# A change to a kernel

A Trainium2 kernel in raw Bass. Each change is traced through the code before it is run; then its result is given, and at the end why.

## The inputs

From the reference program:

~~~python
kernel_name = 'mk_recurrent_d1_jaxref_r4_f577cb'
_drawn_inputs = setup_inputs
def setup_inputs(seed: int=0):
    np.random.seed(seed)
    _w = jnp.asarray
    def _L0_attn_setup():
        import jax, jax.numpy as jnp
        import numpy as np
        NUM_HEADS = 16
        key = jax.random.key(seed)
        ks = jax.random.split(key, 5)
        B, S, H = (2, 512, 256)
        scale = 0.02
        return {'x': jax.random.normal(ks[0], (B, S, H), dtype=jnp.float32), 'w_qkv': jax.random.normal(ks[1], (H, 3 * H), dtype=jnp.float32) * scale, 'b_qkv': jax.random.normal(ks[2], (3 * H,), dtype=jnp.float32) * scale, 'w_out': jax.random.normal(ks[3], (H, H), dtype=jnp.float32) * scale, 'b_out': jax.random.normal(ks[4], (H,), dtype=jnp.float32) * scale}
    _L0_attn_in = _L0_attn_setup()
    def _L0_ffn_setup():
        import jax, jax.numpy as jnp
        import numpy as np
        import math
        D_IN = 256
        FEATURES = (1024, 1024, 256)
        BATCH, SEQ = (8, 512)
        def _conn_dense(kernel_bool, x):
            w = jnp.where(kernel_bool, jnp.float32(1.0), jnp.float32(-1.0))
            return x @ w
        key = jax.random.key(seed)
        kx, kk0, kk1, kk2 = jax.random.split(key, 4)
        x = jax.random.normal(kx, (BATCH, SEQ, D_IN), dtype=jnp.float32)
        k0 = jax.random.randint(kk0, (2 * D_IN, FEATURES[0]), 0, 2).astype(jnp.bool_)
        k1 = jax.random.randint(kk1, (FEATURES[0], FEATURES[1]), 0, 2).astype(jnp.bool_)
        k2 = jax.random.randint(kk2, (FEATURES[1], FEATURES[2]), 0, 2).astype(jnp.bool_)
        s0 = jnp.asarray(1.0 / math.sqrt(2 * D_IN), dtype=jnp.float32)
        s1 = jnp.asarray(1.0 / math.sqrt(FEATURES[0]), dtype=jnp.float32)
        s2 = jnp.asarray(1.0 / math.sqrt(FEATURES[1]), dtype=jnp.float32)
        return {'x': x, 'k0': k0, 'k1': k1, 'k2': k2, 's0': s0, 's1': s1, 's2': s2}
    _L0_ffn_in = _L0_ffn_setup()
    _d = {'L0_attn_x': _L0_attn_in['x'], 'L0_attn_w_qkv': _L0_attn_in['w_qkv'], 'L0_attn_b_qkv': _L0_attn_in['b_qkv'], 'L0_attn_w_out': _L0_attn_in['w_out'], 'L0_attn_b_out': _L0_attn_in['b_out'], 'L0_ffn_k0': _L0_ffn_in['k0'], 'L0_ffn_k1': _L0_ffn_in['k1'], 'L0_ffn_k2': _L0_ffn_in['k2'], 'L0_ffn_s0': _L0_ffn_in['s0'], 'L0_ffn_s1': _L0_ffn_in['s1'], 'L0_ffn_s2': _L0_ffn_in['s2']}
    _x0 = _d['L0_attn_x']
    _d['L0_attn_x'] = jax.random.normal(jax.random.fold_in(jax.random.key(seed), 1), (4, 2048, 256), dtype=_x0.dtype)
    del _x0
    return _d
def setup_inputs(seed=0):
    import zlib
    import numpy as np
    out = dict(_drawn_inputs(seed))
    spreads = {}
    factors = {'L0_attn_w_qkv': 6.412,
     'L0_attn_b_qkv': 6.394,
     'L0_attn_w_out': 4.859,
     'L0_attn_b_out': 5.461}
    for name, (base, spread) in spreads.items():
        noise = np.random.default_rng([zlib.crc32(name.encode()), seed]).standard_normal(out[name].shape)
        drawn = base * np.exp(spread * noise) if base else spread * noise
        out[name] = jnp.asarray(drawn.astype(out[name].dtype))
    for name, factor in factors.items():
        out[name] = (out[name] * factor).astype(out[name].dtype)
    return out
~~~

## The kernel

This version passes the check below. Parts that the changes do not touch are left out, as marked.

~~~python
from contextlib import ExitStack
import numpy as np
import concourse.bass as bass
from concourse import mybir
F32 = mybir.dt.float32
F32R = mybir.dt.float32r
U8 = mybir.dt.uint8
ALU = mybir.AluOpType
ACT = mybir.ActivationFunctionType
AX_X = mybir.AxisListType.X
P = 128
B, S, H = 4, 2048, 256
HEADS, HD = 16, 16
EPS = 1e-5
F0 = 1024
CHUNK = 512
TT = CHUNK // P
NCHUNK = B * S // CHUNK
CPB = S // CHUNK
KH = H // P
KF = F0 // P
GH = 4
NG = HEADS // GH
GROUPS = B * NG
GW = GH * HD
VW = 32
DMA = 16
HI, LO = 0, 1
SPLIT = 2
Q_PARTS = (HI, HI, LO)
K_PARTS = (HI, LO, HI)
PARTS = len(Q_PARTS)
DEPTH = HD * PARTS
DEPTH_MAX = DEPTH + SPLIT
HALF = P // 2
HALVES = 2
PAIRS = GH // HALVES
PIECE = 256
PIECES = B * S // PIECE
PPC = CHUNK // PIECE
# ... lines 41 to 46 stand in the diff
    def __init__(self, nc):
        self.qk = nc.dram_tensor("qk_parts", [2, B, CPB, H, SPLIT, CHUNK], F32, kind="Internal").ap()
        self.v = nc.dram_tensor("v_plain", [NCHUNK, P, TT, H], F32, kind="Internal").ap()
        self.xT = nc.dram_tensor("xn_T", [NCHUNK, P, KH, CHUNK], F32, kind="Internal").ap()
        self.gate = nc.dram_tensor("gate", [NCHUNK, P, TT, H], F32, kind="Internal").ap()
        self.oT = nc.dram_tensor("heads_T", [NCHUNK, H, CHUNK], F32, kind="Internal").ap()
        self.sums = nc.dram_tensor("sums", [NCHUNK, HEADS, CHUNK], F32, kind="Internal").ap()
        self.inv = nc.dram_tensor("inv_sums", [NCHUNK, HEADS, CHUNK], F32, kind="Internal").ap()
class Kept:
    def __init__(self, nc, ctx):
        def sb(name, shape, dt=F32):
            return ctx.enter_context(nc.sbuf_tensor("k_" + name, shape, dt))
        self.identity = sb("identity", [P, P])
        self.mask = sb("mask", [P, CHUNK])
        self.w0 = sb("w0", [P, KH, F0], F32R)
        self.w1 = sb("w1", [P, KF, F0], F32R)
        self.w2 = sb("w2", [P, KF, H], F32R)
        self.sign = sb("sign", [P, 2])
# ... lines 65 to 72 stand in the diff
            return ctx.enter_context(nc.sbuf_tensor("a_" + name, shape, dt))
        def pb(name, shape):
            return ctx.enter_context(nc.psum_tensor("a_" + name, shape, F32))
        def sem(name):
            return ctx.enter_context(nc.semaphore("a_" + name))
# ... lines 78 to 83 left out
        negative = sb("negative", [P, 2])
# ... lines 85 to 91 stand in the diff
        var = sb("var", [P, TT])
        std = sb("std", [P, TT])
        inv = sb("inv", [P, TT])
        newton = sb("newton", [P, TT])
        rstd = sb("rstd", [P, TT])
        xT = [sb(f"xT{n}", [P, KH, CHUNK]) for n in range(2)]
        xT_hi = [sb(f"xT_hi{n}", [P, KH, CHUNK], F32R) for n in range(2)]
        xT_lo = [sb(f"xT_lo{n}", [P, KH, CHUNK], F32R) for n in range(2)]
        qk_parts = [sb(f"qk_parts{n}", [P, 2 * KH, SPLIT, CHUNK], F32R) for n in range(2)]
        v_out = [sb(f"v_out{n}", [P, TT, H]) for n in range(2)]
        qk_ps = pb("qk_ps", [P, 2 * KH, CHUNK])
        v_ps = pb("v_ps", [P, VU, 2, H])
        turned = pb("turned", [P, KH, CHUNK])
        consts = sem("consts")
        scales_loaded, biases_loaded = sem("scales_loaded"), sem("biases_loaded")
        wqkv_loaded = sem("wqkv_loaded")
# ... lines 108 to 114 stand in the diff
        waited = sem("waited")
        ln_stat, ln_aggr, ln_step = sem("ln_stat"), sem("ln_aggr"), sem("ln_step")
        var_ready, std_ready = sem("var_ready"), sem("std_ready")
# ... lines 118 to 124 stand in the diff
        qk_stored = [sem(f"qk_stored{n}") for n in range(2)]
        v_stored = [sem(f"v_stored{n}") for n in range(2)]
        xT_stored = [sem(f"xT_stored{n}") for n in range(2)]
# ... lines 128 to 143 stand in the diff
            load_x(1, 1)
            sp.dma_start(k0s[:], k0.rearrange("(a k p) f -> p (a k) f", a=2, p=P)
                         .rearrange("p (a k) f -> p a k f", a=2)).then_inc(k0_loaded, DMA)
# ... lines 147 to 155 stand in the diff
            def chunk(i, half, par, left):
                b, c = i // CPB, i % CPB
# ... lines 158 to 175 stand in the diff
                sp.wait_ge(xT_stored[par], (NCHUNK // 2 + 1) * DMA)
        @block.gpsimd
        def _(pool):
            pool.memset(kept.identity[:], 0.0).then_inc(consts, 1)
# ... lines 180 to 205 stand in the diff
            pool.wait_ge(blank, K_SLOTS + CPB + 1)
            pool.memset(kept.vst[:, :, :, :, HD:HD + 1], 1.0).then_inc(blank, 1)
            pool.affine_select(out=kept.mask[:, 0:P], in_=kept.mask[:, 0:P], pattern=[[1, P]], compare_op=ALU.is_ge,
                               fill=-3.0e38, base=0, channel_multiplier=-1).then_inc(blank, 1)
        @block.tensor
# ... lines 211 to 216 stand in the diff
                                          kept.identity[:])
                    mm.then_inc(turned_ready, 1)
            products = [(k, w, part) for k in range(KH)
                        for w, part in ((wqkv_hi, xT_hi), (wqkv_hi, xT_lo), (wqkv_lo, xT_hi))]
            def chunk(i, half, par, left):
                pe.wait_ge(xT_low, (i + 1) * KH)
                for m in range(2 * KH):
                    pe.wait_ge(qk_low, i * 2 * KH + m + 1)
                    for n, (k, w, part) in enumerate(products):
                        mm = pe.matmul(qk_ps[:, m], w[:, k, m * P:(m + 1) * P], part[par][:, k, :],
                                       start=(n == 0), stop=(n == len(products) - 1))
                    mm.then_inc(qk_ready, 1)
                if left:
                    turn(i + 1, 1 - par)
                for u in range(VU):
                    pe.wait_ge(v_done, i * VU + u + 1)
                    for t in range(2):
                        at = (2 * u + t) * P
                        for n, (k, w, part) in enumerate(products):
                            mm = pe.matmul(v_ps[:, u, t], part[par][:, k, at:at + P], w[:, k, 2 * H:3 * H],
                                           start=(n == 0), stop=(n == len(products) - 1))
                    mm.then_inc(v_ready, 1)
# ... lines 239 to 245 stand in the diff
            act.dma_start(scales[:, 1:2], s1.partition_broadcast(P)).then_inc(scales_loaded, DMA)
            act.dma_start(scales[:, 2:3], s2.partition_broadcast(P)).then_inc(scales_loaded, DMA)
            with nc.allow_non_contiguous_dma(reason="one bias per partition"):
                act.dma_start(bqk[:], b_qkv[0:2 * H].rearrange("(k p) -> p k", p=P)).then_inc(biases_loaded, DMA)
            for par in range(2):
                act.sem_inc(qk_stored[par], QK_STORES * DMA)
                act.sem_inc(v_stored[par], DMA)
                act.sem_inc(xT_stored[par], DMA)
# ... lines 254 to 265 stand in the diff
                    act.wait_ge(qk_ready, i * 2 * KH + m + 1)
                    act.activation(qk_parts[par][:, m, HI, :], qk_ps[:, m], ACT.Identity,
                                   bias=bqk[:, m:m + 1]).then_inc(qk_high, 1)
# ... lines 269 to 287 stand in the diff
            def statistics(j, half, par, tokens):
                if tokens[0] == 0:
                    dve.wait_ge(x_loaded[par], (half + 1) * DMA)
# ... lines 291 to 321 left out
            def chunk(i, half, par, left):
                def low(m):
                    dve.wait_ge(qk_high, i * 2 * KH + m + 1)
                    dve.scalar_tensor_tensor(qk_parts[par][:, m, LO, :], qk_ps[:, m], bqk[:, m:m + 1],
                                             qk_parts[par][:, m, HI, :].bitcast(F32), ALU.add, ALU.subtract
                                             ).then_inc(qk_low, 1)
                ahead = left > 1
                low(0)
                if ahead:
                    statistics(i + 2, half + 1, par, (0, 1))
                low(1)
                if ahead:
                    statistics(i + 2, half + 1, par, (2, 3))
                low(2)
                if ahead:
                    variance(i + 2)
                low(3)
                if ahead:
                    deviation(i + 2)
                if left:
# ... lines 342 to 347 stand in the diff
                if j == 1:
                    split_x(0, 0)
# ... lines 350 to 363 left out
            dve.tensor_tensor(kept.gate_scale[:, 2:3], kept.gate_scale[:, 0:1], kept.gate_scale[:, 1:2],
                              ALU.mult).then_inc(signs, 1)
            dve.wait_ge(signs, 5)
            dve.tensor_scalar(kept.gate_scale[:, 2:3], kept.gate_scale[:, 2:3], scales[:, 2:3], 4.0, ALU.mult,
# ... lines 368 to 374 stand in the diff
SIG_PARTS = 8
PV_LAG, M_LEAD = 2, 21
LEAD, CATCH_UP = 14, 40
# ... lines 378 to 391 left out
STEPS = len(main_steps())
# ... lines 393 to 399 left out
def attention_events():
    steps, units = main_steps(), max_units()
    out = []
    for n in range(GROUPS):
        base = n * STEPS
        for s, (c, kb, cols, start, stop) in enumerate(steps):
# ... lines 406 to 414 left out
        for u, (pair, ib, kc, k0) in enumerate(units):
# ... lines 416 to 421 left out
        for at, c, what in ((-32, 3, "load_q"), (-31, 3, "load_k"), (-26, 2, "load_q"), (-25, 2, "load_k"),
                            (-14, 1, "load_q"), (-4, 1, "load_k"), (0, 0, "load_q"), (1, 0, "load_k"),
# ... lines 424 to 429 stand in the diff
def pieces_in_order():
    per = PPC * CPB
    last = [PPC * c + k for c in reversed(range(NCHUNK - CPB, NCHUNK)) for k in range(PPC)]
    return list(range(PIECES - per)) + last
def network_events():
# ... lines 435 to 437 left out
    for k in range(PIECES):
        if k == 0:
            spans += [("L0", 0, q, 0, 8) for q in range(USES)]
        spans += [("L1", k, q, lo, hi) for q in range(USES) for lo, hi in ((0, 11), (11, 22), (22, 32))]
# ... lines 442 to 448 stand in the diff
        t, place = places[at * len(places) // len(spans)]
# ... lines 450 to 454 left out
        if end:
            use += 1
            if kind == "L2":
                for part in range(SIG_PARTS):
                    out.append((t + 2 + part // 2, 0.3 + 2 * (part % 2), "recip", k, part))
                out.append((t + 2 + SIG_PARTS // 2, 0.6, "gate", k))
            else:
# ... lines 462 to 488 stand in the diff
    return [(what, *args) for _, _, what, *args in sorted(events, key=lambda e: e[:2])]
def banks_of(order):
    out = {}
    last = {}
    free = {"exp": list(S_POOL), "ring": list(D_POOL), "f": list(F_POOL)}
# ... lines 494 to 500 stand in the diff
            bank = free[kind].pop(0)
# ... lines 502 to 506 left out
def attend_and_combine(nc, x, b_qkv, w_out, b_out, out, scratch, kept):
# ... lines 508 to 513 left out
    banks = banks_of(order)
# ... lines 515 to 517 left out
    NROWS = HALVES * PAIRS * TT
    with ExitStack() as ctx:
        def sb(name, shape, dt=F32):
            return ctx.enter_context(nc.sbuf_tensor("b_" + name, shape, dt))
        def pb(name, shape):
# ... lines 523 to 537 stand in the diff
        u0_hi = sb("u0_hi", [P, KF, PIECE], F32R)
        u0_lo = sb("u0_lo", [P, KF, PIECE], F32R)
# ... lines 540 to 544 left out
        wo = sb("wo", [P, KH, H])
        bo = sb("bo", [P, H])
        bv = sb("bv", [P, KH])
        gate = sb("gate", [P, TT, H])
        xs = sb("xs", [P, TT, H])
        heads_T = sb("heads_T", [P, KH, CHUNK])
# ... lines 551 to 562 stand in the diff
        exp_done = sem("exp_done")
        masked = sem("masked")
        pv_done = sem("pv_done")
        out_done = sem("out_done")
        ring_ready, ring_read = sem("ring_ready"), sem("ring_read")
        neg_done = sem("neg_done")
        max_high = sem("max_high")
        max_rows = sem("max_rows")
# ... lines 571 to 584 stand in the diff
        sig_added, sig_done = sem("sig_added"), sem("sig_done")
        gate_done, gate_stored = sem("gate_done"), sem("gate_stored")
        block = ctx.enter_context(nc.Block())
        x_t, out_t = (a.rearrange("b s h -> (b s) h") for a in (x, out))
        def chunk_of(c):
            return CPB - 1 - c
        def f_bank(use):
            return ps[:, banks["F", use][0]].rearrange("p (t n) -> p t n", t=FPU)
        @block.sync
# ... lines 594 to 621 stand in the diff
                        sp.wait_ge(v_placed, (g - 1) * CPB + chunk_of(c) + 1)
                    b, gg = g // NG, g % NG
# ... lines 624 to 635 left out
                elif what == "M":
                    uses += HALVES
                elif what == "fold_bias":
# ... lines 639 to 644 stand in the diff
                        row = gg * GW + h * HD
                        sp.dma_start(scratch.oT[b * CPB + c, row:row + HD, :], sums_T[h * VW:h * VW + HD, :]
                                     ).then_inc(o_stored[c], DMA)
                    sp.dma_start(scratch.sums[b * CPB + c, gg * GH:(gg + 1) * GH, :], sums_T[HD::VW, :]
                                 ).then_inc(o_stored[c], DMA)
                elif what == "fetch":
                    e, i = arg
                    if e > 0:
                        sp.wait_ge(y_stored, e * DMA)
                    sp.wait_ge(gate_stored, (max(pieces.index(PPC * i + k) for k in range(PPC)) + 1) * DMA)
                    sp.dma_start(gate[:], scratch.gate[i]).then_inc(fetched, DMA)
# ... lines 656 to 682 stand in the diff
                    k, = arg
# ... lines 684 to 694 left out
                elif what == "load_bias":
                    sp.dma_start(wo[:], w_out.rearrange("(k p) f -> p k f", p=P)).then_inc(weights, DMA)
                    sp.dma_start(bo[:], b_out.partition_broadcast(P)).then_inc(weights, DMA)
# ... lines 698 to 707 stand in the diff
                if what == "mask":
# ... lines 709 to 752 left out
                elif what == "bias":
# ... lines 754 to 757 left out
                    pool.tensor_tensor(gated_bias[:, rows], gate[:, rows], bo[:].unsqueeze(1).to_broadcast([P, FPU, H]),
                                       ALU.mult).then_inc(gated, 1)
                    pool.wait_ge(gated, 2 * e + half + 1)
# ... lines 761 to 772 stand in the diff
                    pe.wait_ge(exp_done, count)
                elif reader == "ring":
                    pe.wait_ge(ring_read, count)
                elif reader == "f":
                    pe.wait_ge(f_read, count)
                return ps[:, bank]
            for place, (what, *arg) in enumerate(order):
# ... lines 780 to 790 left out
                elif what == "M":
# ... lines 792 to 798 left out
                    for j in range(HALVES):
                        rows = slice(j * HALF, j * HALF + DEPTH)
                        pe.matmul(outs[j], qst[rows, c, pair, i * P:(i + 1) * P],
                                  kst[rows, k_slot(kc, g % 2), pair, k1:CHUNK], start=True, stop=True
                                  ).then_inc(ring_ready, 1)
# ... lines 804 to 809 stand in the diff
                    g, s = arg
                    c, kb, cols, start, stop = steps[s]
# ... lines 812 to 853 left out
                elif what == "project":
                    e, i, half = arg
                    dst = claimed((place, 0)).rearrange("p (t h) -> p t h", h=H)
                    pe.wait_ge(scaled, KH * (e + 1))
# ... lines 858 to 866 stand in the diff
                if what == "S":
                    g, s, pair = arg
# ... lines 869 to 902 left out
        def _(dve):
# ... lines 904 to 910 left out
            for place, (what, *arg) in enumerate(order):
# ... lines 912 to 944 left out
                elif what == "fold_bias":
                    dve.wait_ge(weights, 3 * DMA)
                    dve.tensor_tensor(bo[:], filled((place, 0))[:, 0:H], bo[:], ALU.add).then_inc(ring_read, 1)
                    dve.wait_ge(ring_read, uses)
# ... lines 949 to 964 stand in the diff
        kept = Kept(nc, ctx)
# ... lines 966 to 986 left out
~~~

## The check

Each version is built for the chip and then run in the instruction-level simulator with its race detector on. The run must end, and the outputs must be finite and agree with the reference within bounds. A version can fail by a data race, a semaphore race, a deadlock, NaN or inf, wrong values, a read of memory that it has not written, or a refusal by the build. The simulator fills memory that was never written with NaN and refuses most reads of bytes that still belong to an earlier tile. The race detector takes semaphore waits and drains, with what follows from them, as order. Queue order serves between TensorE's matmuls and transposes, except in the row-tile case below; on another engine it does not order a compute instruction's write after an earlier compute instruction's read, whatever the distance. It also counts as data races, when nothing orders them, two engines on one PSUM bank and 32-partition quadrant, reads included; two matmuls from different row tiles of one tiling mode into one bank and quadrant; and two Pool instructions in which different Q7 cores both read or both write the same 16 partitions, the cores being counted from each operand's start partition. A wait on an engine's compute instruction covers its earlier compute instructions. Most reads of SBUF or PSUM bytes last written under another tensor's name are refused, padding included.

## Change 1, to the kernel above

~~~diff
--- before.py
+++ after.py
@@ -41,6 +41,7 @@
 FPU = 2
 USES = KF // FPU
 K_SLOTS = CPB + 2
+LOADED_EARLY = (3, 2)
 def k_slot(kc, par):
     return kc if kc < 2 else 2 * kc - 2 + par
 class Scratch:
@@ -65,8 +66,22 @@
         self.gate_scale = sb("gate_scale", [P, 4])
         self.kst = sb("kst", [P, K_SLOTS, PAIRS, CHUNK], F32R)
         self.vst = sb("vst", [P, CPB, TT, GH, VW])
+        self.qst = sb("qst", [P, CPB, PAIRS, CHUNK], F32R)
+        self.xf = sb("xf", [P, KH, PIECE])
+        self.q_loaded = [ctx.enter_context(nc.semaphore(f"k_q_loaded{c}")) for c in range(CPB)]
+        self.k_loaded = [ctx.enter_context(nc.semaphore(f"k_k_loaded{c}")) for c in range(CPB)]
+        self.x_loaded = ctx.enter_context(nc.semaphore("k_x_loaded"))
+def load_parts(sp, scratch, w, dst, parts, g, c, done):
+    b, gg = g // NG, g % NG
+    for r, part in enumerate(parts):
+        src = scratch.qk[w, b, c, gg * GW:(gg + 1) * GW, part]
+        src = src.rearrange("(p j d) n -> j d p n", j=HALVES, d=HD)
+        for j in range(HALVES):
+            row = j * HALF + r * HD
+            sp.dma_start(dst[row:row + HD].bitcast(F32), src[j]).then_inc(done, DMA)
 def normalise_and_project(nc, x, w_qkv, b_qkv, k0, k1, k2, s0, s1, s2, scratch, kept):
     LN_STEPS = 3
+    FIRST_LOADS = 2
     VU = TT // 2
     with ExitStack() as ctx:
         def sb(name, shape, dt=F32):
@@ -85,7 +100,7 @@
         k0s = sb("k0s", [P, 2, KH, F0], U8)
         k1s = sb("k1s", [P, KF, F0], U8)
         k2s = sb("k2s", [P, KF, H], U8)
-        w0_parts = sb("w0_parts", [P, 2, KH, F0], F32R)
+        minus_one = sb("minus_one", [P, 1])
         xs = [sb(f"xs{n}", [P, TT, H]) for n in range(2)]
         stats = sb("stats", [P, TT, 6])
         mean_var = sb("mean_var", [P, TT, 2])
@@ -108,7 +123,7 @@
         wqkv_split = sem("wqkv_split")
         k0_loaded, k1_loaded, k2_loaded = sem("k0_loaded"), sem("k1_loaded"), sem("k2_loaded")
         signs = sem("signs")
-        w0_step = sem("w0_step")
+        w0_first = sem("w0_first")
         w_ready = sem("w_ready")
         blank = sem("blank")
         x_loaded = [sem(f"x_loaded{n}") for n in range(2)]
@@ -118,7 +133,7 @@
         rstd_ready = sem("rstd_ready")
         xn_ready = sem("xn_ready")
         turned_ready = sem("turned_ready")
-        xT_high, xT_low = sem("xT_high"), sem("xT_low")
+        xT_high, xT_low, xT_copied = sem("xT_high"), sem("xT_low"), sem("xT_copied")
         qk_ready, v_ready = sem("qk_ready"), sem("v_ready")
         qk_high, qk_low = sem("qk_high"), sem("qk_low")
         v_done = sem("v_done")
@@ -128,16 +143,13 @@
         QK_STORES = 2 * KH
         block = ctx.enter_context(nc.Block())
         x_t = x.rearrange("b s h -> (b s) h")
-        def over_chunks(engine, chunk):
-            with engine.Fori(0, NCHUNK // 2 - 2) as pair:
-                for par in range(2):
-                    chunk(2 * pair + par, pair, par, 3)
-            for i in range(NCHUNK - 4, NCHUNK):
+        def over_chunks(chunk):
+            for i in range(NCHUNK):
                 chunk(i, i // 2, i % 2, NCHUNK - 1 - i)
         @block.sync
         def _(sp):
             def load_x(j, par):
-                src = x_t[bass.ds(j * CHUNK, CHUNK), :].rearrange("(t p) h -> p t h", p=P)
+                src = x_t[j * CHUNK:(j + 1) * CHUNK, :].rearrange("(t p) h -> p t h", p=P)
                 sp.dma_start(xs[par][:], src).then_inc(x_loaded[par], DMA)
             load_x(0, 0)
             sp.dma_start(wqkv[:], w_qkv.rearrange("(k p) f -> p k f", p=P)).then_inc(wqkv_loaded, DMA)
@@ -147,9 +159,8 @@
             sp.dma_start(k1s[:], k1.rearrange("(k p) f -> p k f", p=P)).then_inc(k1_loaded, DMA)
             sp.dma_start(k2s[:], k2.rearrange("(k p) f -> p k f", p=P)).then_inc(k2_loaded, DMA)
             def store_xT(j, par):
-                sp.wait_ge(xT_high, (j + 1) * KH)
-                sp.dma_start(scratch.xT[bass.ds(j, 1)].rearrange("o p k n -> p (o k) n"),
-                             xT[par][:]).then_inc(xT_stored[par], DMA)
+                sp.wait_ge(xT_copied, (j + 1) * KH)
+                sp.dma_start(scratch.xT[j], xT[par][:]).then_inc(xT_stored[par], DMA)
             sp.wait_ge(turned_ready, KH)
             load_x(2, 0)
             store_xT(0, 0)
@@ -158,18 +169,25 @@
                 for k in range(2 * KH):
                     w, ft = k // KH, k % KH
                     sp.wait_ge(qk_low, (i + 1) * 2 * KH + k + 1)
-                    dst = scratch.qk[w, bass.ds(b, 1), bass.ds(c, 1), ft * P:(ft + 1) * P]
-                    sp.dma_start(dst.rearrange("o q p s n -> p (o q s) n"),
-                                 qk_parts[par][:, k].bitcast(F32)).then_inc(qk_stored[par], DMA)
+                    dst = scratch.qk[w, b, c, ft * P:(ft + 1) * P]
+                    sp.dma_start(dst, qk_parts[par][:, k].bitcast(F32)).then_inc(qk_stored[par], DMA)
                 if left > 2:
                     sp.wait_ge(turned_ready, (i + 2) * KH)
                     load_x(i + 3, 1 - par)
+                if left == FIRST_LOADS:
+                    sp.wait_ge(xT_stored[0], 2 * DMA)
+                    sp.dma_start(kept.xf[:], scratch.xT[0, :, :, 0:PIECE]).then_inc(kept.x_loaded, DMA)
+                    for n in range(2):
+                        sp.wait_ge(qk_stored[n], 3 * QK_STORES * DMA)
+                    sp.wait_ge(blank, K_SLOTS)
+                    for c in LOADED_EARLY:
+                        load_parts(sp, scratch, 1, kept.kst[:, k_slot(c, 0)], K_PARTS, 0, c, kept.k_loaded[c])
+                        load_parts(sp, scratch, 0, kept.qst[:, c], Q_PARTS, 0, c, kept.q_loaded[c])
+                sp.wait_ge(v_done, (i + 2) * VU)
+                sp.dma_start(scratch.v[i], v_out[par][:]).then_inc(v_stored[par], DMA)
                 if left:
                     store_xT(i + 1, 1 - par)
-                sp.wait_ge(v_done, (i + 2) * VU)
-                sp.dma_start(scratch.v[bass.ds(i, 1)].rearrange("o p t h -> p (o t) h"),
-                             v_out[par][:]).then_inc(v_stored[par], DMA)
-            over_chunks(nc.sync, chunk)
+            over_chunks(chunk)
             for par in range(2):
                 sp.wait_ge(qk_stored[par], (NCHUNK // 2 + 1) * QK_STORES * DMA)
                 sp.wait_ge(v_stored[par], (NCHUNK // 2 + 1) * DMA)
@@ -180,26 +198,10 @@
             pool.wait_ge(consts, 1)
             pool.affine_select(out=kept.identity[:], in_=kept.identity[:], pattern=[[-1, P]],
                                compare_op=ALU.not_equal, fill=1.0, base=0, channel_multiplier=1).then_inc(consts, 1)
-            pool.wait_ge(xT_low, KH)
-            pool.wait_ge(k0_loaded, DMA)
-            for k in range(KH):
-                for a in range(2):
-                    pool.tensor_scalar(w0_parts[:, a, k], k0s[:, a, k], 2.0, 0.0, ALU.mult, ALU.add).then_inc(w0_step, 1)
-            pool.wait_ge(w0_step, 2 * KH)
-            for k in range(KH):
-                for half in range(2):
-                    cols = slice(half * F0 // 2, (half + 1) * F0 // 2)
-                    pool.tensor_tensor(kept.w0[:, k, cols], w0_parts[:, 0, k, cols].bitcast(F32),
-                                       w0_parts[:, 1, k, cols].bitcast(F32), ALU.subtract).then_inc(w_ready, 1)
-            pool.wait_ge(k1_loaded, DMA)
-            for k in range(KF):
-                pool.tensor_scalar(kept.w1[:, k, :], k1s[:, k, :], 2.0, -1.0, ALU.mult, ALU.add).then_inc(w_ready, 1)
-            pool.wait_ge(k2_loaded, DMA)
-            for k in range(0, KF, 4):
-                pool.tensor_scalar(kept.w2[:, k:k + 4, :], k2s[:, k:k + 4, :], 2.0, -1.0, ALU.mult, ALU.add
-                                   ).then_inc(w_ready, 1)
+            pool.memset(minus_one[:], -1.0).then_inc(consts, 1)
             for slot in range(K_SLOTS):
                 pool.memset(kept.kst[:, slot].bitcast(F32), 1.0).then_inc(blank, 1)
+            pool.wait_ge(xT_low, KH)
             for c in range(CPB):
                 pool.memset(kept.vst[:, c], 0.0).then_inc(blank, 1)
             pool.memset(kept.mask[:], 0.0).then_inc(blank, 1)
@@ -211,6 +213,8 @@
         def _(pe):
             def turn(j, par):
                 pe.wait_ge(xn_ready, (j + 1) * TT)
+                if j > 0:
+                    pe.wait_ge(xT_copied, j * KH)
                 for ft in range(KH):
                     for t in range(TT):
                         mm = pe.transpose(turned[:, ft, t * P:(t + 1) * P], xs[par][:, t, ft * P:(ft + 1) * P],
@@ -239,7 +243,7 @@
             pe.wait_ge(consts, 2)
             turn(0, 0)
             pe.wait_ge(wqkv_split, 2)
-            over_chunks(nc.tensor, chunk)
+            over_chunks(chunk)
         @block.scalar
         def _(act):
             act.dma_start(scales[:, 0:1], s0.partition_broadcast(P)).then_inc(scales_loaded, DMA)
@@ -254,12 +258,28 @@
             def std_of(j):
                 act.wait_ge(var_ready, j + 1)
                 act.activation(std[:], var[:], ACT.Sqrt).then_inc(std_ready, 1)
-            def copy_turned(j, half, par):
+            def copy_high(j, par):
+                for ft in range(KH):
+                    act.wait_ge(turned_ready, j * KH + ft + 1)
+                    act.activation(xT_hi[par][:, ft, :], turned[:, ft, :], ACT.Copy).then_inc(xT_high, 1)
+            def copy_whole(j, half, par):
                 act.wait_ge(xT_stored[par], (half + 1) * DMA)
                 for ft in range(KH):
-                    act.wait_ge(turned_ready, j * KH + ft + 1)
-                    act.activation(xT[par][:, ft, :], turned[:, ft, :], ACT.Copy)
-                    act.activation(xT_hi[par][:, ft, :], turned[:, ft, :], ACT.Copy).then_inc(xT_high, 1)
+                    act.wait_ge(xT_low, j * KH + ft + 1)
+                    act.activation(xT[par][:, ft, :], turned[:, ft, :], ACT.Copy).then_inc(xT_copied, 1)
+            def convert(n):
+                if n < KH:
+                    act.wait_ge(k0_loaded, DMA)
+                    act.activation(kept.w0[:, n, :], k0s[:, 0, n, :], ACT.Copy, scale=2.0).then_inc(w0_first, 1)
+                elif n < KH + KF:
+                    act.wait_ge(k1_loaded, DMA)
+                    act.activation(kept.w1[:, n - KH, :], k1s[:, n - KH, :], ACT.Identity, bias=minus_one[:],
+                                   scale=2.0).then_inc(w_ready, 1)
+                elif n < KH + KF + 2:
+                    act.wait_ge(k2_loaded, DMA)
+                    four = slice((n - KH - KF) * 4, (n - KH - KF + 1) * 4)
+                    act.activation(kept.w2[:, four, :], k2s[:, four, :], ACT.Identity, bias=minus_one[:],
+                                   scale=2.0).then_inc(w_ready, 1)
             def chunk(i, half, par, left):
                 act.wait_ge(qk_stored[par], (half + 1) * QK_STORES * DMA)
                 for m in range(2 * KH):
@@ -269,19 +289,25 @@
                 if left > 1:
                     std_of(i + 2)
                 if left:
-                    copy_turned(i + 1, half + par, 1 - par)
+                    copy_high(i + 1, 1 - par)
                 act.wait_ge(v_stored[par], (half + 1) * DMA)
                 for u in range(VU):
                     act.wait_ge(v_ready, i * VU + u + 1)
                     act.activation(v_out[par][:, 2 * u:2 * u + 2, :], v_ps[:, u], ACT.Copy).then_inc(v_done, 1)
+                if left:
+                    copy_whole(i + 1, half + par, 1 - par)
+                if i > 0:
+                    convert(i - 1)
             act.sem_inc(v_done, VU)
             std_of(0)
             act.wait_ge(wqkv_loaded, DMA)
             act.activation(wqkv_hi[:], wqkv[:], ACT.Copy).then_inc(wqkv_split, 1)
-            copy_turned(0, 0, 0)
+            copy_high(0, 0)
             std_of(1)
+            copy_whole(0, 0, 0)
+            act.wait_ge(consts, 3)
             act.wait_ge(biases_loaded, DMA)
-            over_chunks(nc.scalar, chunk)
+            over_chunks(chunk)
         @block.vector
         def _(dve):
             dve.sem_inc(qk_low, 2 * KH)
@@ -342,6 +368,11 @@
                     split_x(i + 1, 1 - par)
                 if ahead:
                     scaled(i + 2, par, range(TT))
+                if KH <= i < 2 * KH:
+                    k = i - KH
+                    dve.wait_ge(w0_first, k + 1)
+                    dve.scalar_tensor_tensor(kept.w0[:, k, :], k0s[:, 1, k, :], -2.0, kept.w0[:, k, :].bitcast(F32),
+                                             ALU.mult, ALU.add).then_inc(w_ready, 1)
             for j in range(2):
                 statistics(j, 0, j, range(TT))
                 variance(j)
@@ -368,7 +399,7 @@
                               ALU.mult).then_inc(signs, 1)
             dve.wait_ge(signs, 6)
             dve.tensor_scalar(kept.gate_scale[:, 3:4], kept.gate_scale[:, 2:3], -1.0, None, ALU.mult).then_inc(signs, 1)
-            over_chunks(nc.vector, chunk)
+            over_chunks(chunk)
 KB = S // P
 P_SLOTS = 4
 U_SLOTS = 2
@@ -424,6 +455,8 @@
                             (-12, 3, "load_v"), (-8, 2, "load_v"), (-5, 1, "load_v"), (-1, 0, "load_v"),
                             (-9, 3, "place_v"), (-5, 2, "place_v"), (-1, 1, "place_v"), (3, 0, "place_v")):
             if n == 0 and what != "place_v":
+                if c in LOADED_EARLY and what != "load_v":
+                    continue
                 at = min(at, -LEAD - 1)
             out.append((base + at, 3.5, what, n, c))
     return out
@@ -442,7 +475,7 @@
         if k + 1 < PIECES:
             spans += [("L0", k + 1, q, 0, 8) for q in range(USES)]
         spans += [("L2", k, 0, lo, hi) for lo, hi in ((0, 11), (11, 22), (22, 32))]
-    out = [(-LEAD - 1, 3.6, "load_x", 0), (-LEAD - 1, 3.7, "split_x", 0)]
+    out = [(-LEAD - 1, 3.7, "split_x", 0)]
     use = split = 0
     needed = {}
     for at, (kind, k, q, lo, hi) in enumerate(spans):
@@ -462,27 +495,24 @@
                 split += 1
                 needed["L1" if kind == "L0" else "L2", k] = split
     return out
-COMBINE = (("fetch", 0), ("fetch_heads", 0), ("invert", 1), ("bias", 2), ("spread", 4), ("scale", 5),
-           ("project", 8))
-COMBINE_LATE = (("fetch", 0), ("fetch_heads", 0), ("invert", 1), ("bias", 1), ("spread", 2), ("scale", 3),
-                ("project", 5))
-COMBINE_LAST = (("fetch", -8), ("bias", -6), ("fetch_heads", 0), ("invert", 0.1), ("spread", 0.2), ("scale", 0.3),
-                ("project", 0.4))
+COMBINE = (("fetch", 0), ("fetch_heads", 0), ("bias", 2), ("invert", 3), ("spread", 5), ("scale", 6), ("project", 9))
+COMBINE_LATE = (("fetch", 0), ("fetch_heads", 0), ("bias", 1), ("invert", 2), ("spread", 3), ("scale", 4),
+                ("project", 6))
 def combine_events():
     out = []
     chunks = [(n * STEPS + 4, n - NG, COMBINE) for n in range(NG, GROUPS - 1)]
     base = (GROUPS - 1) * STEPS
-    chunks += [(base, NCHUNK - CPB - 1, COMBINE), (base + 11, NCHUNK - 1, COMBINE_LATE),
-               (base + 18, NCHUNK - 2, COMBINE_LATE), (base + 28, NCHUNK - 3, COMBINE_LATE),
-               (base + STEPS + PV_LAG + 1, NCHUNK - 4, COMBINE_LAST)]
+    chunks += [(base, NCHUNK - CPB - 1, COMBINE), (base + 12, NCHUNK - 1, COMBINE_LATE),
+               (base + 20, NCHUNK - 2, COMBINE_LATE), (base + 28, NCHUNK - 3, COMBINE_LATE),
+               (base + 35, NCHUNK - 4, COMBINE_LATE)]
     for e, (t, i, stages) in enumerate(chunks):
         for n, (what, gap) in enumerate(stages):
             if what in ("bias", "scale", "project"):
-                spread = 0.5 if stages is COMBINE_LAST and what != "bias" else 1
-                out += [(t + gap + spread * half, 1.0 + 0.001 * n, what, e, i, half) for half in range(2)]
+                out += [(t + gap + half, 1.0 + 0.001 * n, what, e, i, half) for half in range(2)]
             else:
                 out.append((t + gap, 3.7 + 0.001 * n, what, e, i))
-    return out
+    out += [(base + 34, 3.9, "last_weights"), (base + STEPS + PV_LAG, 1.0, "last_sums")]
+    return out + [(base + STEPS + PV_LAG, 2.0 + half, "last_project", half) for half in range(2)]
 def in_order():
     events = attention_events() + network_events() + combine_events()
     events += [(-LEAD - 1, 3.8, "load_bias"), (4, 1.0, "fold_bias")]
@@ -494,7 +524,8 @@
     counts = {"exp": 0, "ring": 0, "f": 0}
     for at, (what, *arg) in enumerate(order):
         kind, number = {"S": ("exp", HALVES), "M": ("ring", HALVES), "negmax": ("ring", 1), "fold_bias": ("ring", 1),
-                        "project": ("ring", 1), "F": ("f", 1)}.get(what, (None, 0))
+                        "project": ("ring", 1), "last_sums": ("ring", 1), "last_project": ("ring", 1),
+                        "F": ("f", 1)}.get(what, (None, 0))
         if what == "F" and arg[6] != 0:
             continue
         for k in range(number):
@@ -523,15 +554,13 @@
             return ctx.enter_context(nc.psum_tensor("b_" + name, shape, F32))
         def sem(name):
             return ctx.enter_context(nc.semaphore("b_" + name))
-        identity, mask, kst, vst = kept.identity, kept.mask, kept.kst, kept.vst
-        qst = sb("qst", [P, CPB, PAIRS, CHUNK], F32R)
+        identity, mask, kst, vst, qst, xf = kept.identity, kept.mask, kept.kst, kept.vst, kept.qst, kept.xf
         v_in = sb("v_in", [P, CPB, TT, GW])
         probs = sb("probs", [P, P_SLOTS, GH, CHUNK])
         part_max = [sb(f"part_max{n}", [P, NROWS, CPB]) for n in range(2)]
         neg_max = sb("neg_max", [P, P])
         max_parts = sb("max_parts", [NROWS, SPLIT, P], F32R)
         sums_T = sb("sums_T", [P, CHUNK])
-        xf = sb("xf", [P, KH, PIECE])
         x_hi = sb("x_hi", [P, KH, PIECE], F32R)
         x_lo = sb("x_lo", [P, KH, PIECE], F32R)
         u = sb("u", [P, U_SLOTS, FPU, PIECE])
@@ -551,12 +580,14 @@
         sums = sb("sums", [P, HEADS * CHUNK // P])
         inv = sb("inv", [P, KH, CHUNK])
         gated_bias = inv[:].rearrange("p k n -> p (k n)").rearrange("p (t h) -> p t h", h=H)
+        LAST_HEADS = (NG - 1) * GH
+        LAST_ROWS = LAST_HEADS * HD - P
+        sum_of, wo_last = xf[:, 0, 0:P], xf[:, 1, 0:H]
         bv_wide = heads_T[:, :, 0:P]
         ps = pb("ps", [P, len(S_POOL + D_POOL + F_POOL), CHUNK])
         pv_ps = pb("pv_ps", [P, CHUNK])
         padded = sem("padded")
-        q_loaded = [sem(f"q_loaded{c}") for c in range(CPB)]
-        k_loaded = [sem(f"k_loaded{c}") for c in range(CPB)]
+        q_loaded, k_loaded, x_loaded = kept.q_loaded, kept.k_loaded, kept.x_loaded
         v_loaded = [sem(f"v_loaded{c}") for c in range(CPB)]
         v_placed = sem("v_placed")
         s_ready = sem("s_ready")
@@ -571,14 +602,16 @@
         o_stored = [sem(f"o_stored{c}") for c in range(CPB)]
         O_STORES = GH + 1
         weights, bv_spread, bias_added = sem("weights"), sem("bv_spread"), sem("bias_added")
-        fetched, heads_fetched = sem("fetched"), sem("heads_fetched")
+        fetched, sums_fetched, heads_fetched = sem("fetched"), sem("sums_fetched"), sem("heads_fetched")
         FETCHES = 2
         gated, bias_done = sem("gated"), sem("bias_done")
         inverted, inv_stored, inv_spread = sem("inverted"), sem("inv_stored"), sem("inv_spread")
         PER = P // HD
         scaled = sem("scaled")
         y_gated, y_ready, y_stored = sem("y_gated"), sem("y_ready"), sem("y_stored")
-        x_loaded = sem("x_loaded")
+        last_blank, last_loaded = sem("last_blank"), sem("last_loaded")
+        last_summed, last_inverted, last_scaled = sem("last_summed"), sem("last_inverted"), sem("last_scaled")
+        last_projected, last_gated = sem("last_projected"), sem("last_gated")
         x_high, x_split = sem("x_high"), sem("x_split")
         f_ready, f_read = sem("f_ready"), sem("f_read")
         u_high, u_split = sem("u_high"), sem("u_split")
@@ -594,28 +627,20 @@
         def _(sp):
             def tokens(a, i):
                 return a[i * CHUNK:(i + 1) * CHUNK, :].rearrange("(t p) h -> p t h", p=P)
-            def load_parts(w, dst, parts, g, c, done):
-                b, gg = g // NG, g % NG
-                for r, part in enumerate(parts):
-                    src = scratch.qk[w, b, c, gg * GW:(gg + 1) * GW, part]
-                    src = src.rearrange("(p j d) n -> j d p n", j=HALVES, d=HD)
-                    for j in range(HALVES):
-                        row = j * HALF + r * HD
-                        sp.dma_start(dst[row:row + HD].bitcast(F32), src[j]).then_inc(done, DMA)
             uses = 0
             for what, *arg in order:
                 if what == "load_q":
                     g, c = arg
                     if g > 0:
                         sp.wait_ge(s_ready, (g - 1) * SCORES + (last_step[c] + 1) * GH)
-                    load_parts(0, qst[:, c], Q_PARTS, g, c, q_loaded[c])
+                    load_parts(sp, scratch, 0, qst[:, c], Q_PARTS, g, c, q_loaded[c])
                 elif what == "load_k":
                     g, c = arg
                     if c >= 2 and g > 1:
                         sp.wait_ge(s_ready, (g - 2) * SCORES + (last_key[c] + 1) * GH)
                     elif c < 2 and g > 0:
                         sp.wait_ge(s_ready, (g - 1) * SCORES + (last_key[c] + 1) * GH)
-                    load_parts(1, kst[:, k_slot(c, g % 2)], K_PARTS, g, c, k_loaded[c])
+                    load_parts(sp, scratch, 1, kst[:, k_slot(c, g % 2)], K_PARTS, g, c, k_loaded[c])
                 elif what == "load_v":
                     g, c = arg
                     if g > 0:
@@ -639,6 +664,8 @@
                     uses += 1
                 elif what == "keep":
                     g, c = arg
+                    if (g, c) == (GROUPS - 1, 0):
+                        continue
                     b, gg = g // NG, g % NG
                     sp.wait_ge(out_done, g * CPB + chunk_of(c) + 1)
                     for h in range(GH):
@@ -656,27 +683,48 @@
                     sp.dma_start(xs[:], tokens(x_t, i)).then_inc(fetched, DMA)
                 elif what == "fetch_heads":
                     e, i = arg
-                    sp.wait_ge(o_stored[i % CPB], (i // CPB + 1) * NG * O_STORES * DMA)
-                    sp.dma_start(sums[:], scratch.sums[i].rearrange("h (j n) -> (h j) n", j=P // HEADS)
-                                 ).then_inc(heads_fetched, DMA)
-                    sp.dma_start(heads_T[:], scratch.oT[i].rearrange("(k p) n -> p k n", p=P)
-                                 ).then_inc(heads_fetched, DMA)
+                    if e < NCHUNK - 1:
+                        sp.wait_ge(o_stored[i % CPB], (i // CPB + 1) * NG * O_STORES * DMA)
+                        sp.dma_start(sums[:], scratch.sums[i].rearrange("h (j n) -> (h j) n", j=P // HEADS)
+                                     ).then_inc(sums_fetched, DMA)
+                        sp.dma_start(heads_T[:], scratch.oT[i].rearrange("(k p) n -> p k n", p=P)
+                                     ).then_inc(heads_fetched, 2 * DMA)
+                    else:
+                        sp.wait_ge(o_stored[i % CPB], (GROUPS - 1) * O_STORES * DMA)
+                        sp.dma_start(sums[0:LAST_HEADS * P // HEADS],
+                                     scratch.sums[i, 0:LAST_HEADS].rearrange("h (j n) -> (h j) n", j=P // HEADS)
+                                     ).then_inc(sums_fetched, DMA)
+                        sp.dma_start(heads_T[:, 0, :], scratch.oT[i, 0:P]).then_inc(heads_fetched, DMA)
+                        sp.dma_start(heads_T[0:LAST_ROWS, 1, :], scratch.oT[i, P:P + LAST_ROWS]).then_inc(heads_fetched, DMA)
                 elif what == "invert":
                     e, i = arg
+                    n = HEADS if e < NCHUNK - 1 else LAST_HEADS
                     sp.wait_ge(inverted, e + 1)
-                    sp.dma_start(scratch.inv[i].rearrange("h (j n) -> (h j) n", j=P // HEADS), sums[:]
-                                 ).then_inc(inv_stored, DMA)
+                    sp.dma_start(scratch.inv[i, 0:n].rearrange("h (j n) -> (h j) n", j=P // HEADS),
+                                 sums[0:n * P // HEADS]).then_inc(inv_stored, DMA)
                 elif what == "spread":
                     e, i = arg
                     sp.wait_ge(inv_stored, (e + 1) * DMA)
                     sp.wait_ge(bias_done, 2 * (e + 1))
                     src = scratch.inv[i].rearrange("(k h) n -> h k n", k=KH)
                     for h in range(PER):
-                        sp.dma_start(inv[h * HD:(h + 1) * HD], src[h].partition_broadcast(HD)).then_inc(inv_spread, DMA)
+                        n = KH if e < NCHUNK - 1 or PER + h < LAST_HEADS else 1
+                        sp.dma_start(inv[h * HD:(h + 1) * HD, 0:n], src[h, 0:n].partition_broadcast(HD)
+                                     ).then_inc(inv_spread, DMA)
+                elif what == "last_weights":
+                    sp.wait_ge(last_blank, 2)
+                    for h in range(GH):
+                        row = (LAST_HEADS + h) * HD
+                        sp.dma_start(wo_last[h * VW:h * VW + HD], w_out[row:row + HD, :]).then_inc(last_loaded, DMA)
+                elif what == "last_project":
+                    half, = arg
+                    rows = slice(half * FPU, (half + 1) * FPU)
+                    sp.wait_ge(y_ready, 2 * NCHUNK + half + 1)
+                    sp.dma_start(tokens(out_t, NCHUNK - CPB)[:, rows], xs[:, rows]).then_inc(y_stored, DMA)
                 elif what == "project":
                     e, i, half = arg
                     uses += 1
-                    if half == 1:
+                    if half == 1 and e < NCHUNK - 1:
                         sp.wait_ge(y_ready, 2 * (e + 1))
                         sp.dma_start(tokens(out_t, i), xs[:]).then_inc(y_stored, DMA)
                 elif what == "load_x":
@@ -698,10 +746,10 @@
                     with nc.allow_non_contiguous_dma(reason="one bias per partition"):
                         sp.dma_start(bv[:], b_qkv[2 * H:3 * H].rearrange("(k p) -> p k", p=P)).then_inc(weights, DMA)
             for c in range(CPB):
-                sp.wait_ge(o_stored[c], GROUPS * O_STORES * DMA)
+                sp.wait_ge(o_stored[c], (GROUPS - (c == 0)) * O_STORES * DMA)
             sp.wait_ge(gate_stored, PIECES * DMA)
             sp.wait_ge(inv_stored, NCHUNK * DMA)
-            sp.wait_ge(y_stored, NCHUNK * DMA)
+            sp.wait_ge(y_stored, (NCHUNK + 1) * DMA)
         @block.gpsimd
         def _(pool):
             for what, *arg in order:
@@ -761,12 +809,18 @@
                     pool.tensor_tensor(xs[:, rows], xs[:, rows], gated_bias[:, rows], ALU.add).then_inc(bias_done, 1)
                 elif what == "scale":
                     e, i, k = arg
-                    pool.wait_ge(heads_fetched, (e + 1) * FETCHES * DMA)
+                    n = P if e < NCHUNK - 1 or k == 0 else LAST_ROWS
+                    pool.wait_ge(heads_fetched, (e + 1) * 2 * DMA)
                     pool.wait_ge(inv_spread, (e + 1) * PER * DMA)
-                    pool.tensor_tensor(heads_T[:, k, :], heads_T[:, k, :], inv[:, k, :], ALU.mult).then_inc(scaled, 1)
+                    pool.tensor_tensor(heads_T[0:n, k, :], heads_T[0:n, k, :], inv[0:n, k, :], ALU.mult).then_inc(scaled, 1)
+                elif what == "last_weights":
+                    pool.memset(xf[:], 0.0).then_inc(last_blank, 1)
+                    pool.wait_ge(last_blank, 1)
+                    at = sum_of.rearrange("p (h w) -> p h w", w=VW)
+                    pool.affine_select(out=at, in_=at, pattern=[[-VW, GH], [0, VW]], compare_op=ALU.not_equal, fill=1.0,
+                                       base=-HD, channel_multiplier=1).then_inc(last_blank, 1)
         @block.tensor
         def _(pe):
-            pe.wait_ge(padded, 1)
             def claimed(use):
                 bank, reader, count = banks[use]
                 if reader == "exp":
@@ -804,6 +858,7 @@
                 elif what == "negmax":
                     g, c = arg
                     dst = claimed((place, 0))
+                    pe.wait_ge(padded, 1)
                     pe.wait_ge(neg_done, g * CPB + chunk_of(c) + 1)
                     pe.transpose(dst[:, 0:P], neg_max[:], identity[:]).then_inc(ring_ready, 1)
                 elif what == "PV":
@@ -858,9 +913,26 @@
                     for t in range(FPU):
                         at = (half * FPU + t) * P
                         for k in range(KH):
-                            mm = pe.matmul(dst[:, t], heads_T[:, k, at:at + P], wo[:, k, :],
+                            n = P if e < NCHUNK - 1 or k == 0 else LAST_ROWS
+                            mm = pe.matmul(dst[:, t], heads_T[0:n, k, at:at + P], wo[0:n, k, :],
                                            start=(k == 0), stop=(k == KH - 1))
                     mm.then_inc(ring_ready, 1)
+                elif what == "last_sums":
+                    dst = claimed((place, 0))
+                    pe.wait_ge(out_done, GROUPS * CPB)
+                    pe.wait_ge(last_blank, 2)
+                    for half in range(2):
+                        cols = slice(half * PIECE, (half + 1) * PIECE)
+                        pe.matmul(dst[:, cols], sum_of, sums_T[:, cols], start=True, stop=True).then_inc(last_summed, 1)
+                elif what == "last_project":
+                    half, = arg
+                    dst = claimed((place, 0)).rearrange("p (t h) -> p t h", h=H)
+                    pe.wait_ge(last_scaled, half + 1)
+                    pe.wait_ge(last_loaded, GH * DMA)
+                    for t in range(FPU):
+                        at = (half * FPU + t) * P
+                        mm = pe.matmul(dst[:, t], sums_T[:, at:at + P], wo_last, start=True, stop=True)
+                    mm.then_inc(last_projected, 1)
         @block.scalar
         def _(act):
             for place, (what, *arg) in enumerate(order):
@@ -949,16 +1021,36 @@
                     dve.sem_inc(bias_added, 1)
                 elif what == "invert":
                     e, i = arg
-                    dve.wait_ge(heads_fetched, (e + 1) * FETCHES * DMA)
-                    dve.reciprocal(sums[:], sums[:]).then_inc(inverted, 1)
+                    rows = slice(0, P if e < NCHUNK - 1 else LAST_HEADS * P // HEADS)
+                    dve.wait_ge(sums_fetched, (e + 1) * DMA)
+                    dve.reciprocal(sums[rows], sums[rows]).then_inc(inverted, 1)
                 elif what == "project":
                     e, i, half = arg
                     rows = slice(half * FPU, (half + 1) * FPU)
                     src = filled((place, 0)).rearrange("p (t h) -> p t h", h=H)
                     dve.wait_ge(bias_done, 2 * (e + 1))
-                    dve.tensor_tensor(gate[:, rows], src, gate[:, rows], ALU.mult).then_inc(ring_read, 1)
+                    dve.wait_ge(scaled, KH * (e + 1))
+                    dve.tensor_tensor(gated_bias[:, rows], src, gate[:, rows], ALU.mult).then_inc(ring_read, 1)
                     dve.wait_ge(ring_read, uses)
-                    dve.tensor_tensor(xs[:, rows], xs[:, rows], gate[:, rows], ALU.add).then_inc(y_ready, 1)
+                    dve.tensor_tensor(xs[:, rows], xs[:, rows], gated_bias[:, rows], ALU.add).then_inc(y_ready, 1)
+                elif what == "last_sums":
+                    src = ps[:, banks[place, 0][0]]
+                    for half in range(2):
+                        cols = slice(half * PIECE, (half + 1) * PIECE)
+                        dve.wait_ge(last_summed, 2)
+                        dve.reciprocal(heads_T[:, 0, cols], src[:, cols]).then_inc(last_inverted, 1)
+                        dve.wait_ge(last_inverted, half + 1)
+                        dve.tensor_tensor(sums_T[:, cols], sums_T[:, cols], heads_T[:, 0, cols], ALU.mult
+                                          ).then_inc(last_scaled, 1)
+                elif what == "last_project":
+                    half, = arg
+                    rows = slice(half * FPU, (half + 1) * FPU)
+                    src = ps[:, banks[place, 0][0]].rearrange("p (t h) -> p t h", h=H)
+                    dve.wait_ge(last_projected, half + 1)
+                    dve.tensor_tensor(gated_bias[:, rows], src, gate[:, rows], ALU.mult).then_inc(last_gated, 1)
+                    dve.wait_ge(last_gated, half + 1)
+                    dve.wait_ge(y_ready, 2 * NCHUNK)
+                    dve.tensor_tensor(xs[:, rows], xs[:, rows], gated_bias[:, rows], ALU.add).then_inc(y_ready, 1)
 def build(nc, a, out):
     scratch = Scratch(nc)
     with ExitStack() as ctx:
~~~

### Trace

1. Hunks in order.
- `LOADED_EARLY`, `load_parts` and the names `qst`, `xf`, `q_loaded`, `k_loaded`, `x_loaded` move into `Kept`.
- `w0_parts` goes and `minus_one` comes in. Semaphores `w0_first` and `xT_copied` are new.
- `over_chunks` is unrolled with static indices. `store_xT` waits on `xT_copied`. First loads are issued at `left == 2`.
- Weight conversion moves from Pool to ScalarE, plus a VectorE step for `w0`.
- `turn` waits on `xT_copied`; `copy_turned` becomes `copy_high` and `copy_whole`.
- The event lists drop the early loads. `COMBINE_LAST` is replaced by `COMBINE_LATE` at `base + 35`, with `last_weights`, `last_sums` and `last_project`.
- The second phase gets the matching handlers, `sums_fetched`, partial shapes for the last combine, and `gated_bias` as the product's destination.

2. First loads. At `left == 2`, i = 13. SP waits `xT_stored[0]` at 2*16 (one seed, chunk 0) before reading `scratch.xT[0]`. Only SP issues these stores, and the store of chunk 2 first needs ScalarE's `copy_whole(2)`, which waits `(half + 1) * DMA` with half = 1, that is 32. No mixed count is possible there. `qk_stored[n]` at 3*64 means seed plus two chunks each, 0 to 3, which is batch 0. `blank` at 6 covers the `kst` memsets. This closes.

3. Does `convert` cover all weights? Calls are n = 0..14: two `w0`, eight `w1`, two `w2`, the rest none. `w_ready` gets 10 from ScalarE and 2 from VectorE at i = 2 and 3. For k = 0, VectorE waits `w0_first` 1, which ScalarE raises at i = 1. k = 1 waits for 2, raised at i = 2. Values: 2*k0 minus 2*k1 equals the old difference. `minus_one` is written by Pool's third `consts` increment, and ScalarE waits `consts` 3 before the chunk loop. Closed.

4. Does the turned bank get overwritten early? `turn(j)` waits `xT_copied` at j*KH. `copy_whole(j - 1)` follows `xT_low`, hence follows the split's read of the bank. ScalarE's chunk i ends with `copy_whole(i + 1)`, and PE turns i + 2 in chunk i + 1. No cycle: in chunk i, `copy_whole` needs `xT_stored`, which SP issues after `v_done` of earlier chunks. SP now stores v before `store_xT`, and v needs only `v_ready`. Closed.

5. The constant in `sum_of`. The affine value is p - 16 - 32h, so fill 1.0 lands at p = 16, 48, 80, 112, the sum rows (HD = 16, VW = 32). The matmul copies each head's sum to its 32 rows. `wo_last` has zeros outside the 16 head rows of each block, from the memset. Both are views of `xf`, written by Pool and DMA before `last_blank` 2 and `last_loaded` 64. Numerically sound. Whether Pool's `memset(xf[:])` is ordered after the last `split_x` read rests on left-out lines.

6. Where do the last events fall in `order`? The number of steps is left out, but the printed tables fix it. `kst[..., k1:CHUNK]` and the mask keep keys at or above the query, so chunk 3 takes 4 key blocks, then 8, 12, 16: 40 steps. Loads of q at -32, -26, -14, 0 would be previous-group steps 8, 14, 26, 40, each just past 4, 12, 24, 40. `place_v` at -9, -5, -1, 3 gives 31, 35, 39, 43, just past PV of key chunks 3, 2, 1, 0 in the last query chunk. So STEPS = 40 is supported.

7. Times in the last group. `last_sums` is at `(base + STEPS + PV_LAG, 1.0)` = (base+42, 1.0). The last combine starts at base+35 with `COMBINE_LATE`, whose `("project", 6)` is entry n = 6. Half 0 is at (base+41, 1.006). Half 1 is at 35 + 6 + 1: (base+42, 1.006). The sort key is `e[:2]`, so the order is project half 0, `last_sums`, project half 1, `last_project` 0, `last_project` 1. Every engine walks this order.

8. Does `last_sums` use anything that project half 1 still needs? VectorE runs `dve.reciprocal(heads_T[:, 0, cols], src[:, cols])` for cols 0:256 and 256:512. PE's project half 1 reads `heads_T[0:n, k, at:at + P]` with half = 1, FPU = 2, so at = 256 and 384, k = 0 and 1. The second reciprocal overwrites exactly the k = 0 bytes that this projection reads.

9. What could order them? VectorE waits `last_summed` at 2, incremented by PE's two `last_sums` matmuls, which PE issues before project half 1. A wait covers earlier instructions on that engine, so it covers project half 0 but not half 1. VectorE's wait on project half 1's result, through `filled`, comes only after its own `last_sums` block. `dve.wait_ge(last_inverted, half + 1)` is VectorE's own count. On PE's side, project half 1 waits `claimed(...)`, which is a `ring_read` count, and `scaled` at KH*16 = 32, already reached for half 0. VectorE's `last_sums` raises `last_inverted` and `last_scaled`, never `ring_read`, and PE reads `last_scaled` only in `last_project`, after project half 1. Neither direction is ordered.

10. Is the first half safe? The reciprocal on 0:256 follows project half 0, whose `ring_ready` VectorE waited on through `filled`. It also follows Pool's scaling by `scaled`. That part closes; the collision is at columns 256 to 511 of slice 0. The Trainium skill describes engines as independent processors with semaphore-only ordering.

11. Ring counts. `last_sums` is counted as a ring use in `banks_of`, yet raises no `ring_read`. Depending on the size of `D_POOL`, left out, a later claim could ask for a count never reached. That would come after the clash of step 9, at `last_project`.

12. Remaining places. The last combine reads `heads_T[0:64, 1]` and matching `inv` rows: for h < 4, n = 2 and rows up to 64; LAST_ROWS = 192 - 128 = 64. `heads_fetched` gains 32 for each combine. Both close. `bias` writes `gated_bias` over `inv`, and `project` now writes there too, after waiting `scaled`. This closes.

13. Forecast: PE's read of `heads_T[:, 0, 256:512]` in project half 1 and VectorE's reciprocal write of the same bytes have no order on any schedule. The race detector should report it. Wrong values would follow from the same clash, and a hang on the ring count is only possible. A data race is the likeliest first failure; the remaining doubt is the inferred step count.

Verdict before the run: it fails with a data race (chance of passing: 14 in 100).

### Result

The version failed with a data race.

~~~text
RaceCondition: Single-core race (core 0)
WRITE(b_heads_T) without proper synchronization with prior op READ(b_heads_T) which is PE instruction #14913, but this WRITE is only synchronized with PE instructions through #14912.
Prior Instruction I-29214 :  PE Matmult wait:S[b_scaled]>=32 out=[dt.float32@b_ps_set+2560:[[3584, 128], [1, 256]]] in=[dt.float32@b_wo_set:[[512, 128], [1, 256]], dt.float32@b_heads_T_set+256:[[1024, 128], [1, 128]]] start_tensor_calc=True stop_tensor_calc=False tile_size=(128, 128) tile_position=(0, 0) 
Current Instruction I-42156 : DVE Reciprocal wait:S[b_last_summed]>=2 out=[dt.float32@b_heads_T_set+256:[[1024, 128], [1, 256]]] in=[dt.float32@b_ps_set+2304:[[3584, 128], [1, 256]]]  update:S[b_last_inverted]++1
~~~

## Trying a fix

Steps 7 to 9 found this. DVE Reciprocal I-42156 writes `b_heads_T_set+256`, which PE Matmult I-29214 (#14913) of project half 1 reads; `b_last_summed>=2` reaches only #14912. One repair is to put `last_sums` behind that projection and settle step 11's count.

~~~diff
--- before.py
+++ after.py
@@ -512,5 +512,5 @@
             else:
                 out.append((t + gap, 3.7 + 0.001 * n, what, e, i))
-    out += [(base + 34, 3.9, "last_weights"), (base + STEPS + PV_LAG, 1.0, "last_sums")]
+    out += [(base + 34, 3.9, "last_weights"), (base + STEPS + PV_LAG, 1.5, "last_sums")]
     return out + [(base + STEPS + PV_LAG, 2.0 + half, "last_project", half) for half in range(2)]
 def in_order():
@@ -1043,4 +1043,5 @@
                         dve.tensor_tensor(sums_T[:, cols], sums_T[:, cols], heads_T[:, 0, cols], ALU.mult
                                           ).then_inc(last_scaled, 1)
+                    dve.sem_inc(ring_read, 1)
                 elif what == "last_project":
                     half, = arg
~~~

At 1.5, `last_sums` follows project half 1 at 1.006 and precedes `last_project` at 2.0. VectorE then waits for that projection through `filled` before either reciprocal. With a two-bank ring, `last_project` 1 would claim the bank of `last_sums`; the added `ring_read` increment follows both `last_inverted` waits and supplies its count. The left-out bank lines and a fault hidden behind the first are the remaining risk. Chance of passing: 84 in 100.

The patched version passed the check.

The pass confirms that `last_sums` behind project half 1 removes the race; the patched version was not run on a chip. The patch cures the fault and gives up the chance for `last_sums` to run ahead of that projection. Moving only the last combine's start from base + 35 to base + 34 would not do: SP's `fetch` waits `y_stored` at 15 * DMA, and in its event order SP would reach it before project half 1 of the combine before, at base + 35, where it issues the 15th of those stores. The added `ring_read` increment guesses at `D_POOL` and at left-out lines of `banks_of`, so its need is unproven.

## Why change 1 failed

The rule comes from the message: a write must be ordered after another engine's earlier read, and a wait on PE covers only PE instructions up to the one that raised the count. Before the change there was no `last_sums`: the last combine's projection was the last use of `heads_T`, and no later event wrote over it.

A chip could be harmed too: the Trainium skill's architecture page calls unsynchronised access to one memory by independent engines a real hazard, and reciprocals could enter the projection. That chip run was not run.

The trace in hindsight. The forecast was right. Steps 7 to 9 decided it.

Step 1 is false in saying that `LOADED_EARLY` and `load_parts` move into `Kept`: both stand at module level, and only the tensors and semaphores move into the class.

Step 3, "2*k0 minus 2*k1", is false: the code takes `k0s[:, 0]` and `k0s[:, 1]`, two halves of k0.

Step 4, "v needs only `v_ready`", is false: ScalarE also runs `act.wait_ge(v_stored[par], (half + 1) * DMA)`; no cycle follows. Its claim that ScalarE's chunk i ends with `copy_whole(i + 1)` is also false: for i > 0, `convert(i - 1)` comes after it.

Step 6 inferred 40 steps without `main_steps`. The results support it: the failure has `last_sums` at 1.0 ahead of project half 1 at (base+42, 1.006), and the pass at 1.5 fits a place behind it, both in time base+42.

The hang suspected in step 11 rested on unseen ring sizes. The patched version adds a `ring_read` increment, so its pass does not tell whether the failing version would have hung. Step 5 left the `xf` ordering open; the pass settles it for the simulator.

To carry over. When a new stage reuses a buffer as scratch and its place comes from sorted event times, compute the sort keys against the buffer's last reader, then check that the writer's wait reaches that reader and not merely an earlier instruction on its engine.
